# A change to a kernel

A Trainium2 kernel in raw Bass. Each change is traced through the code before it is run; then its result is given, and at the end why.

## The inputs

The reference program's inputs, by name, type and shape:

~~~text
x: float32 [6250, 256]
src: int32 [200000]
dst: int32 [200000]
L0_gnn_Wk: float32 [256, 256]
L0_gnn_bk: float32 [256]
L0_gnn_Wq: float32 [256, 256]
L0_gnn_bq: float32 [256]
L0_gnn_Wv: float32 [256, 256]
L0_gnn_bv: float32 [256]
L0_gnn_Wa: float32 [256, 256]
L0_gnn_ba: float32 [256]
L0_gnn_rel_att: float32 [8, 32, 32]
L0_gnn_rel_msg: float32 [8, 32, 32]
L0_gnn_rel_pri: float32 [8]
L0_gnn_skip: float32 []
L0_mix_kln_weight: float32 [8, 1, 32]
L0_mix_kln_bias: float32 [8, 1, 32]
L0_mix_vln_weight: float32 [8, 1, 32]
L0_mix_vln_bias: float32 [8, 1, 32]
L0_ffn_Wg: float32 [256, 8]
L0_ffn_bg: float32 [8]
L0_ffn_W1: float32 [8, 256, 1024]
L0_ffn_b1: float32 [8, 1024]
L0_ffn_W2: float32 [8, 1024, 256]
L0_ffn_b2: float32 [8, 256]
~~~

## The kernel

This version passes the check below. Parts that the changes do not touch are left out, as marked.

~~~python
from contextlib import ExitStack
import concourse.bass as bass
from concourse import mybir
F32 = mybir.dt.float32
I32 = mybir.dt.int32
U32 = mybir.dt.uint32
ALU = mybir.AluOpType
ACT = mybir.ActivationFunctionType
X = mybir.AxisListType.X
P = 128
N = 6250
E = 200000
D = 256
H = 8
DK = D // H
HALVES = D // P
NT = 50
RT = -(-N // P)
NP = NT * P
SLOTS = 8
GROUPS = 8
FAST = SLOTS * GROUPS
UNROLL = 3
BLOCKS = 13
EROWS = BLOCKS * P
SCHED = 512
SKIP = 65536.0
PASSES = -(-RT * GROUPS // UNROLL)
NEG = -1.0e30
LN_EPS = 1e-5
NE = 8
HID = 1024
HC = HID // P
TOK = 2 * P
PJ = 9
ATT = 30
SPL = 12
FFN = 12
def bcast(ap, dims):
    return ap.to_broadcast(dims)
def build(nc, a, out):
    kvd = nc.dram_tensor("kv_table", (NP, 2 * D), F32, kind="Internal").ap()
    xntd = nc.dram_tensor("xn_transposed", (NT, P, D), F32, kind="Internal").ap()
    aggd = nc.dram_tensor("aggregated", (NT, P, D), F32, kind="Internal").ap()
    rpd = nc.dram_tensor("row_pointers", ((NT + 1) * P, 1), I32, kind="Internal").ap()
    schedd = nc.dram_tensor("schedule", (SCHED, 2), I32, kind="Internal").ap()
    with ExitStack() as root:
        root.enter_context(nc.allow_non_contiguous_dma(reason="columns of a few thousand entries, once"))
        def sb(ctx, name, shape, dt=F32):
            return ctx.enter_context(nc.sbuf_tensor(name, shape, dt))
        def pb(ctx, name, shape, dt=F32):
            return ctx.enter_context(nc.psum_tensor(name, shape, dt))
        def sem(name):
            return root.enter_context(nc.semaphore(name))
        ident = sb(root, "ident", [P, P])
        ones = sb(root, "ones", [P, P])
# ... lines 57 to 71 left out
        sched = sb(att, "sched", [1, 2 * SCHED], I32)
        idx_tab = sb(att, "idx_tab", [P, NT * FAST], I32)
        neg_tab = sb(att, "neg_tab", [P, NT * FAST])
# ... lines 75 to 90 left out
        first = sb(pre, "first", [P, BLOCKS], I32)
# ... lines 92 to 107 left out
        fpos_i = sb(pre, "fpos_i", [P, SCHED // P], I32)
        fpos = sb(pre, "fpos", [P, SCHED // P])
# ... lines 110 to 117 left out
        sch_f = sb(pre, "sch_f", [P, SCHED // P, 4])
# ... lines 119 to 154 left out
        acc = sb(att, "acc", [P, NT, D])
        m_tab = sb(att, "m_tab", [P, NT, H])
        z_tab = sb(att, "z_tab", [P, NT, H])
        kv = [sb(att, f"kv{k}", [P, SLOTS, 2 * D]) for k in range(UNROLL)]
        idx = [sb(att, f"idx{k}", [P, SLOTS], I32) for k in range(UNROLL)]
        prod = sb(att, "prod", [P, SLOTS * D])
        ex = [sb(att, f"ex{k}", [P, (SLOTS + 1) * H]) for k in range(UNROLL)]
        hmax = [sb(att, f"hmax{k}", [P, H]) for k in range(UNROLL)]
        mnew = [sb(att, f"mnew{k}", [P, H]) for k in range(UNROLL)]
        zsum = [sb(att, f"zsum{k}", [P, H]) for k in range(UNROLL)]
        o_pos = sb(att, "o_pos", [P, 2])
        o_posi = sb(att, "o_posi", [P, 1], I32)
# ... lines 167 to 169 left out
        att_ps = ExitStack()
        ps_sum = [pb(att_ps, f"ps_sum{k}", [P, 512]) for k in range(UNROLL)]
        att_ps.close()
        att.close()
# ... lines 174 to 200 left out
        ffn_ps = ExitStack()
        ps_h = pb(ffn_ps, "ps_h", [P, 4, 2, TOK])
        ps_y = pb(ffn_ps, "ps_y", [P, 2, 2, D])
        ps_a = pb(ffn_ps, "ps_a", [P, 2, D])
        ps_b = pb(ffn_ps, "ps_b", [P, 512])
        names = """pool_const w_in small_in first_in dve_pre dve_prj dve_att dve_pjl dve_attl dve_spt dve_spl dve_ffl ffn_step dve_step act_pre pe_pre
            block_ready rows_in start_ready start_out end_in window_in sched_ready sched_out sched_in prep_done
            tables_ready pool_step pool_ready
            xnt_ready kvst_ready st_free xnt_out kv_out x2_free x_in0 x_in1 x_free var_ready std_ready xn_ready xt_ps hss_ready hstd_ready
            nh_ready proj_ps gram_ps x_loaded prj_stored gram_done mix_ready
            o_idx o_winin o_kvidx o_gath o_sready o_pready o_vready o_sum att_done agg_out agg_ready left
            w_ffn w_ffns fx_in fagg_in fxn_in agt_ps agt_sb res_ps var2 std2 x3_ready x3_ps x3_sb gate_ps gate_d gate_e gate_n wd_ready wdt_ps wdt_sb
            b2_ps h_ps h_sb y_ps y_used out_ready outd in_free b1_ps ffn_const""".split()
        S = {n: sem(n) for n in names}
        idx_ready = [sem(f"idx_ready{k}") for k in range(UNROLL)]
        kv_free = [sem(f"kv_free{k}") for k in range(UNROLL)]
        gathered = [sem(f"gathered{k}") for k in range(UNROLL)]
        s_ready = [sem(f"s_ready{k}") for k in range(UNROLL)]
        p_ready = [sem(f"p_ready{k}") for k in range(UNROLL)]
        v_ready = [sem(f"v_ready{k}") for k in range(UNROLL)]
        summed = [sem(f"summed{k}") for k in range(UNROLL)]
        def chain(eng, s, i=0, per=0, first=0):
            n = [0]
            def link(ins, carry=False):
                n[0] += 1
                ins.then_inc(s, 1)
                eng.wait_ge(s, i * per + first + n[0])
                if carry:
                    eng.sem_inc(S["dve_step"], 1)
            link.n = n
            return link
        src_rows = a["src"]
        dst_rows = a["dst"]
        block = root.enter_context(nc.Block())
        def gather(pool, dst_ap, table, idx_ap, bound, s):
            pool.indirect_dma_start(out=dst_ap, out_offset=None, in_=table,
                                    in_offset=bass.IndirectOffsetOnAxis(ap=idx_ap, axis=0),
                                    bounds_check=bound, oob_is_err=False).then_inc(s, 16)
        def pool_wait(pool, s, value):
            pool.wait_ge(s, value)
            pool.sem_inc(S["pool_step"], 1)
        @block.sync
        def _(sp):
            sp.dma_start(first[:, :], dst_rows.rearrange("(j q) c -> q j c", q=P)[:, :, 0]).then_inc(S["first_in"], 16)
            for n, w in enumerate(("Wq", "Wk", "Wv", "Wa")):
                sp.dma_start(w_raw[:, n], a["L0_gnn_" + w].rearrange("(c p) n -> p c n", p=P)).then_inc(S["w_in"], 16)
# ... lines 247 to 269 left out
            sp.wait_ge(S["sched_out"], 16)
            sp.dma_start(sched[:, :], schedd.rearrange("(a f) w -> a (f w)", a=1)).then_inc(S["sched_in"], 16)
            sp.wait_ge(S["prep_done"], 1)
            with sp.Fori(0, NT // 2) as i:
                sp.wait_ge(S["x_free"], i + 1)
                for b in range(2):
                    sp.dma_start(xt[:, b, :], a["x"][bass.ds((2 * i + b) * P, P), :]).then_inc(S[f"x_in{b}"], 16)
            sp.wait_ge(S["att_done"], 1)
            sp.dma_start(aggd.rearrange("t p f -> p t f"), acc[:, :, :]).then_inc(S["agg_out"], 16)
            sp.wait_ge(S["agg_out"], 16)
            sp.wait_ge(S["left"], 3)
# ... lines 281 to 288 left out
            sp.sem_inc(S["x2_free"], 1)
            def load(i):
                sp.dma_start(fagg[:, :, :], aggd[bass.ds(2 * i, 2)].rearrange("t p f -> p t f")).then_inc(S["fx_in"], 16)
                sp.dma_start(fxnt[:, :, :, :], xntd[bass.ds(2 * i, 2)].rearrange("t p (c f) -> p t c f", c=HALVES))\
                    .then_inc(S["fx_in"], 16)
                sp.dma_start(fx[:, :, :], a["x"][bass.ds(2 * i * P, TOK), :].rearrange("(t p) f -> p t f", p=P))\
                    .then_inc(S["fx_in"], 16)
            def store(i):
                sp.wait_ge(S["out_ready"], i + 1)
                sp.dma_start(out[bass.ds(2 * i * P, TOK), :].rearrange("(t p) f -> p t f", p=P), x2[:, :, :])\
                    .then_inc(S["outd"], 16)
                sp.wait_ge(S["outd"], 16 * i + 16)
                sp.sem_inc(S["x2_free"], 1)
            load(0)
            with sp.Fori(0, NT // 2 - 1) as i:
# ... lines 304 to 309 left out
        def _(pool):
            g = nc.gpsimd
            g.memset(ident[:, :], 0.0).then_inc(S["pool_const"], 1)
            g.memset(ones[:, :], 1.0).then_inc(S["pool_const"], 1)
            g.memset(rel[:, :, :, :], 0.0).then_inc(S["pool_const"], 1)
            g.iota(node_i[:, :], [[P, NT]], base=0, channel_multiplier=1).then_inc(S["pool_const"], 1)
            g.iota(slot_i[:, :], [[1, FAST]], base=0, channel_multiplier=0).then_inc(S["pool_const"], 1)
            g.iota(fpos_i[:, :], [[P, SCHED // P]], base=0, channel_multiplier=1).then_inc(S["pool_const"], 1)
            g.iota(k3_i[:, :], [[UNROLL, SCHED]], base=0, channel_multiplier=0).then_inc(S["pool_const"], 1)
            g.memset(upto[:, :], 1.0).then_inc(S["pool_const"], 1)
            g.memset(head_mask[:, :], 1.0).then_inc(S["pool_const"], 1)
# ... lines 321 to 336 left out
            for t in range(NT):
                gather(pool, window[:, t, :], src_rows, start_i[:, t:t + 1], E, S["window_in"])
            pool.sem_inc(S["st_free"], 1)
            with pool.Fori(0, NT // 2) as i:
                for b in range(2):
                    pool_wait(pool, S["xnt_ready"], 2 * i + b + 1)
                    pool.dma_start(xntd[bass.ds(2 * i + b, 1)].rearrange("t p f -> p (t f)"),
                                   xnt[:, b].rearrange("p c f -> p (c f)")).then_inc(S["xnt_out"], 16)
                    pool_wait(pool, S["kvst_ready"], 2 * i + b + 1)
                    pool.dma_start(kvd[bass.ds((2 * i + b) * P, P), :], kvst[:, b, :]).then_inc(S["kv_out"], 16)
                pool_wait(pool, S["xnt_out"], 32 * i + 32)
                pool_wait(pool, S["kv_out"], 32 * i + 32)
                pool.sem_inc(S["st_free"], 1)
            pool.wait_ge(S["mix_ready"], 1)
            for k in range(UNROLL):
                g.memset(kv[k][:, :, :], 0.0).then_inc(kv_free[k], 1)
            for s in range(SLOTS):
                g.memset(iota8[:, s:s + 1], float(s)).then_inc(S["pool_ready"], 1)
            pool.wait_ge(S["tables_ready"], 1)
            passes = pool.value_load(counts[0:1, 0:1], min_val=1, max_val=PASSES)
            with pool.Fori(0, passes) as i:
                for k in range(UNROLL):
                    pool_wait(pool, idx_ready[k], i + 1)
                    pool_wait(pool, kv_free[k], i + 1)
                    for s in range(SLOTS):
                        gather(pool, kv[k][:, s, :], kvd, idx[k][:, s:s + 1], N - 1, gathered[k])
            flag = pool.value_load(counts[0:1, 1:2], min_val=0, max_val=1)
            with pool.If(flag > 0):
                with pool.Fori(0, NT) as t:
                    n = pool.value_load(over_n[0:1, bass.ds(t, 1)], min_val=1, max_val=E // SLOTS + 1)
                    n0 = pool.value_load(over_n[0:1, bass.ds(t + NT, 1)], min_val=0, max_val=E // SLOTS + NT)
                    with pool.Fori(0, n) as i:
                        pool_wait(pool, S["o_idx"], n0 + i + 1)
                        gather(pool, o_win[:, :], src_rows, o_posi[:, 0:1], E, S["o_winin"])
                        pool_wait(pool, S["o_kvidx"], n0 + i + 1)
                        for s in range(SLOTS):
                            gather(pool, kv[0][:, s, :], kvd, idx[0][:, s:s + 1], N - 1, S["o_gath"])
            pool.sem_inc(S["left"], 1)
            pool.wait_ge(S["agg_ready"], 1)
            g.iota(topi[:, 0, :], [[1, NE]], base=0, channel_multiplier=0).then_inc(S["ffn_const"], 1)
        @block.tensor
        def _(pe):
            mm = nc.tensor.matmul
            pe.wait_ge(S["dve_pre"], 1)
            for c in range(4):
                w = min(512, EROWS - 512 * c)
                ins = mm(ps_first[:, c, 0:w], ones[:, :], spread[:, 512 * c:512 * c + w], start=True, stop=True)
            ins.then_inc(S["pe_pre"], 1)
            pe.wait_ge(S["w_in"], 64)
            pe.wait_ge(S["small_in"], 16 * 33)
            pe.wait_ge(S["dve_pre"], 2)
            for half in range(HALVES):
                cin = slice(half * P, (half + 1) * P)
                for hc in range(HALVES):
                    for n in range(3):
                        r = qdiag[:, hc] if n == 0 else rel[:, n - 1, hc]
                        ins = mm(ps_w[:, n, half * D + hc * P:half * D + (hc + 1) * P], w_raw[:, n, hc, cin], r,
                                 start=True, stop=True)
            ins.then_inc(S["pe_pre"], 1)
            for half in range(HALVES):
                cin = slice(half * P, (half + 1) * P)
                for hc in range(HALVES):
                    ins = mm(ps_small[:, half * D + hc * P:half * D + (hc + 1) * P], w_raw[:, 3, hc, cin], adiag[:, :],
                             start=True, stop=True)
            ins.then_inc(S["pe_pre"], 1)
            pe.wait_ge(S["dve_pre"], 3)
            for n in range(3):
                for hc in range(HALVES):
                    r = qdiag[:, hc] if n == 0 else rel[:, n - 1, hc]
                    ins = mm(ps_w[:, n, hc * P:(hc + 1) * P], bcast(b_col[:, n, hc:hc + 1], [P, P]), r,
                             start=True, stop=True)
            ins.then_inc(S["pe_pre"], 1)
            pe.wait_ge(S["dve_pre"], 4)
            nc.tensor.transpose(ps_small[0:NT, 0:P], deg_f[:, :], ident[:, :]).then_inc(S["pe_pre"], 1)
            pe.wait_ge(S["dve_pre"], 5)
            mm(ps_small[:, 128:128 + NT], bcast(tng[:, 0:1], [NT, P]), upto[:, :], start=True, stop=True)
            mm(ps_small[:, 192:192 + NT], bcast(tng[:, 0:1], [NT, P]), ident[0:NT, 0:NT], start=True, stop=True)
            mm(ps_small[:, 256:256 + NT], bcast(tng[:, 1:2], [NT, P]), upto[:, :], start=True, stop=True)
            mm(ps_small[:, 320:320 + NT], bcast(tng[:, 1:2], [NT, P]), ident[0:NT, 0:NT], start=True, stop=True)
            mm(ps_small[:, 384:385], bcast(tng[:, 3:4], [NT, P]), ones[0:NT, 0:1], start=True, stop=True)\
                .then_inc(S["pe_pre"], 1)
            pe.wait_ge(S["prep_done"], 1)
            mm(ps_g[:, :], zeros[:, 0:P], zeros[:, :], start=True, stop=False, skip_group_check=True).then_inc(S["gram_ps"], 1)
            with pe.Fori(0, NT // 2) as i:
                for b in range(2):
# ... lines 422 to 425 left out
                for b in range(2):
                    pe.wait_ge(S["xnt_ready"], 2 * i + b + 1)
                    for c in range(HALVES):
                        mm(ps_q[:, b, 0:D], xnt[:, b, c, :], wq[:, c, :], start=(c == 0), stop=(c == HALVES - 1))
                    for c in range(HALVES):
                        ins = mm(ps_kv[:, b, :], xnt[:, b, c, :], wkv[:, c, :], start=(c == 0), stop=(c == HALVES - 1))
                    ins.then_inc(S["proj_ps"], 1)
                for b in range(2):
                    pe.wait_ge(S["nh_ready"], 2 * i + b + 1)
                    for c in range(HALVES):
                        cs = slice(c * P, (c + 1) * P)
                        mm(ps_g[:, cs], nh[:, b, cs], nh[:, b, cs], start=False, stop=False, skip_group_check=True)
                    mm(ps_g[:, D:2 * D], ones[:, :], nh[:, b, :], start=False, stop=False,
                       skip_group_check=True).then_inc(S["gram_ps"], 1)
            pe.wait_ge(S["tables_ready"], 1)
            passes = pe.value_load(counts[0:1, 0:1], min_val=1, max_val=PASSES)
            with pe.Fori(0, passes) as i:
                for k in range(UNROLL):
                    pe.wait_ge(v_ready[k], i + 1)
                    for s in range(SLOTS):
                        ins = mm(ps_sum[k][:, 0:D], ident[:, :], kv[k][:, s, D:2 * D], start=(s == 0), stop=(s == SLOTS - 1))
                    ins.then_inc(summed[k], 1)
                    pe.wait_ge(summed[k], i + 1)
                    pe.sem_inc(kv_free[k], 1)
            flag = pe.value_load(counts[0:1, 1:2], min_val=0, max_val=1)
            with pe.If(flag > 0):
                with pe.Fori(0, NT) as t:
                    n = pe.value_load(over_n[0:1, bass.ds(t, 1)], min_val=1, max_val=E // SLOTS + 1)
                    n0 = pe.value_load(over_n[0:1, bass.ds(t + NT, 1)], min_val=0, max_val=E // SLOTS + NT)
                    with pe.Fori(0, n) as i:
                        pe.wait_ge(S["o_vready"], n0 + i + 1)
                        for s in range(SLOTS):
                            ins = mm(ps_sum[0][:, 0:D], ident[:, :], kv[0][:, s, D:2 * D], start=(s == 0), stop=(s == SLOTS - 1))
                        ins.then_inc(S["o_sum"], 1)
            pe.sem_inc(S["left"], 1)
            pe.wait_ge(S["agg_ready"], 1)
            pe.wait_ge(S["w_ffns"], 64)
            nc.tensor.transpose(ps_b[:, 0:NE * HC], b1r[:, :], ident[0:NE * HC, 0:NE * HC]).then_inc(S["b1_ps"], 1)
            pe.wait_ge(S["w_ffn"], 16 * 2 * NE)
            pe.wait_ge(S["ffn_const"], 2)
            with pe.Fori(0, NT // 2) as i:
# ... lines 467 to 473 left out
                for b in range(2):
                    for c in range(HALVES):
                        mm(ps_a[:, b, :], faggt[:, b, c, :], a_fold[:, c, :], start=(c == 0), stop=False, skip_group_check=True)
                    for c in range(HALVES):
                        ins = mm(ps_a[:, b, c * P:(c + 1) * P], fxnt[:, b, c, :], mix_w[:, c, :], start=False,
                                 stop=(c == 1), skip_group_check=True)
                ins.then_inc(S["res_ps"], 1)
                pe.wait_ge(S["x3_ready"], i + 1)
# ... lines 482 to 486 left out
                for b in range(2):
                    for c in range(HALVES):
                        ins = mm(ps_b[:, 64 + b * NE:64 + (b + 1) * NE], x3t[:, c, b * P:(b + 1) * P], wg[:, c, :],
                                 start=(c == 0), stop=(c == HALVES - 1), skip_group_check=True)
                ins.then_inc(S["gate_ps"], 1)
                def up(e):
                    for q in range(HC // 2):
                        pe.wait_ge(S["h_sb"], 32 * i + 4 * e + q + 1)
                        for j in range(2):
                            c0 = (2 * q + j) * P
                            for c in range(HALVES):
                                ins = mm(ps_h[:, q, j, :], w1[:, e, c, c0:c0 + P], x3t[:, c, :],
                                         start=(c == 0), stop=(c == HALVES - 1), skip_group_check=True)
                        ins.then_inc(S["h_ps"], 1)
                def down(e):
                    pe.wait_ge(S["h_sb"], 32 * i + 4 * (e + 1) + 4)
                    pe.wait_ge(S["y_used"], 8 * i + e + 1)
                    for b in range(2):
                        for c in range(HC):
                            ins = mm(ps_y[:, e % 2, b, :], hid[:, e % 2, c, b * P:(b + 1) * P], w2[:, e, c, :],
                                     start=(c == 0), stop=(c == HC - 1))
                    ins.then_inc(S["y_ps"], 1)
# ... lines 509 to 521 left out
        @block.scalar
        def _(act):
            ac = nc.scalar.activation
            act.wait_ge(S["small_in"], 16 * 33)
# ... lines 526 to 540 left out
            with act.Fori(0, passes) as i:
                for k in range(UNROLL):
                    act.wait_ge(s_ready[k], i + 1)
                    ac(ex[k][:, :], ex[k][:, :], ACT.Exp).then_inc(p_ready[k], 1)
            flag = act.value_load(counts[0:1, 1:2], min_val=0, max_val=1)
            with act.If(flag > 0):
                with act.Fori(0, NT) as t:
                    n = act.value_load(over_n[0:1, bass.ds(t, 1)], min_val=1, max_val=E // SLOTS + 1)
                    n0 = act.value_load(over_n[0:1, bass.ds(t + NT, 1)], min_val=0, max_val=E // SLOTS + NT)
                    with act.Fori(0, n) as i:
                        act.wait_ge(S["o_sready"], n0 + i + 1)
                        ac(ex[0][:, :], ex[0][:, :], ACT.Exp).then_inc(S["o_pready"], 1)
            act.sem_inc(S["left"], 1)
            act.wait_ge(S["agg_ready"], 1)
# ... lines 555 to 579 left out
        def _(dve):
# ... lines 581 to 592 left out
            dve.wait_ge(S["act_pre"], 1)
            link(ts(alpha, alpha, 1.0, None, ALU.add))
            link(v.reciprocal(alpha, alpha))
            link(ts(two_minus_alpha, alpha, -1.0, 2.0, ALU.mult, ALU.add))
            link(ts(aba[:, :], aba[:, :], alpha, None, ALU.mult))
            link(ts(pri[:, :], pri[:, :], float(DK) ** -0.5, None, ALU.mult))
            for hc in range(HALVES):
                ts(qdiag[:, hc, :], ident[:, :], pri[:, hc:hc + 1], None, ALU.mult)
            ts(adiag[:, :], ident[:, :], alpha, None, ALU.mult).then_inc(S["dve_pre"], 1)
            dve.wait_ge(S["pe_pre"], 3)
            v.tensor_copy(wq[:, :, :], ps_w[:, 0, :].rearrange("p (c n) -> p c n", c=HALVES))
# ... lines 604 to 608 left out
            for c in range(4):
                w = min(512, EROWS - 512 * c)
                ins = v.tensor_copy(firsts[:, 512 * c:512 * c + w], ps_first[:, c, 0:w])
            link(ins)
            link(v.tensor_copy(node_f[:, :], node_i[:, :]))
            with dve.Fori(0, NT) as t:
                ts(junk[:, :], firsts[:, :], node_f[:, bass.ds(t, 1)], 0.0, ALU.is_lt, ALU.add,
                   accum_out=coarse[:, bass.ds(t, 1)]).then_inc(S["dve_att"], 1)
                dve.wait_ge(S["dve_att"], t + 1)
            link(ts(block_f[:, :], coarse[:, :], -1.0, 0.0, ALU.add, ALU.max))
            v.tensor_copy(block_i[:, :], block_f[:, :]).then_inc(S["block_ready"], 1)
            dve.wait_ge(S["rows_in"], 16 * NT)
            with dve.Fori(0, NT) as t:
                ts(junk[:, 0:P], rows[:, bass.ds(t, 1), :].rearrange("p a c -> p (a c)"), node_f[:, bass.ds(t, 1)], 0.0,
                   ALU.is_lt, ALU.add, accum_out=fine[:, bass.ds(t, 1)]).then_inc(S["dve_att"], 1)
                dve.wait_ge(S["dve_att"], NT + t + 1)
            link(stt(start_f[:, :], block_f[:, :], float(P), fine[:, :], ALU.mult, ALU.add))
            v.tensor_copy(start_i[:, 0:NT], start_f[:, :]).then_inc(S["start_ready"], 1)
            dve.wait_ge(S["end_in"], 16)
            link(v.tensor_copy(end_f[:, :], end_i[:, :]))
            link(tt(deg_f[:, :], end_f[:, :], start_f[:, :], ALU.subtract))
            ts(valid[:, :], deg_f[:, :], 0.5, None, ALU.is_gt).then_inc(S["dve_pre"], 1)
            dve.wait_ge(S["pe_pre"], 5)
            link(red(tmax[:, :], ps_small[0:NT, 0:P], X, ALU.max))
            link(ts(tint[:, 0:1], tmax[:, :], float(SLOTS - 1), None, ALU.add))
            link(ts(tint[:, 1:2], tint[:, 0:1], 3, None, ALU.logical_shift_right))
            link(v.tensor_copy(tng[:, 2:3], tint[:, 1:2]))
            link(ts(tng[:, 0:1], tng[:, 2:3], 1.0, float(GROUPS), ALU.max, ALU.min))
            link(ts(tng[:, 3:4], tng[:, 2:3], -float(GROUPS), 0.0, ALU.add, ALU.max))
            ts(tng[:, 1:2], tng[:, 3:4], 1.0, None, ALU.max).then_inc(S["dve_pre"], 1)
            dve.wait_ge(S["pe_pre"], 6)
            v.tensor_copy(gend[:, :], ps_small[:, 128:128 + NT])
            v.tensor_copy(grow[:, :], ps_small[:, 192:192 + NT])
            v.tensor_copy(orow[:, 0:NT], ps_small[:, 256:256 + NT])
            link(v.tensor_copy(orow[:, NT:2 * NT], ps_small[:, 320:320 + NT]))
            v.tensor_copy(over_n[:, 0:NT], orow[0:1, NT:2 * NT])
            link(tt(over_n[:, NT:2 * NT], orow[0:1, 0:NT], orow[0:1, NT:2 * NT], ALU.subtract))
            link(v.tensor_copy(fpos[:, :], fpos_i[:, :]))
            for c in range(SCHED // P):
                link(ts(junk[:, 0:RT], gend[:, 0:RT], fpos[:, c:c + 1], 0.0, ALU.is_le, ALU.add,
                        accum_out=sch_f[:, c, 0:1]))
                link(stt(junk[:, 0:RT], gend[:, 0:RT], fpos[:, c:c + 1], grow[:, 0:RT], ALU.is_le, ALU.mult,
                         accum_out=sch_f[:, c, 1:2]))
                link(tt(sch_f[:, c, 2:3], fpos[:, c:c + 1], sch_f[:, c, 1:2], ALU.subtract))
            link(ts(sch_f[:, :, 2], sch_f[:, :, 2], float(GROUPS - 1), None, ALU.min))
            link(stt(sch_f[:, :, 3], sch_f[:, :, 0], float(GROUPS), sch_f[:, :, 2], ALU.mult, ALU.add))
            v.tensor_copy(sch_i[:, :, 0], sch_f[:, :, 0])
            v.tensor_copy(sch_i[:, :, 1], sch_f[:, :, 3]).then_inc(S["sched_ready"], 1)
            link(v.tensor_copy(k3_f[:, :], k3_i[:, :]))
            link(ts(junk[0:1, 0:SCHED], k3_f[:, :], gend[0:1, RT - 1:RT], 0.0, ALU.is_lt, ALU.add, accum_out=cnt_f[:, 0:1]))
            link(ts(cnt_f[:, 1:2], ps_small[0:1, 384:385], 0.5, None, ALU.is_gt))
            link(v.tensor_copy(counts[:, 0:2], cnt_f[:, 0:2]))
            link(v.tensor_copy(slot_f[:, :], slot_i[:, :]))
            neg3 = neg_tab[:, :].rearrange("p (t s) -> p t s", t=NT)
            link(tt(neg3, bcast(slot_f[:, :].unsqueeze(1), [P, NT, FAST]), bcast(deg_f[:, :].unsqueeze(2), [P, NT, FAST]),
                    ALU.is_ge))
            dve.wait_ge(S["window_in"], 16 * NT)
            link(stt(idx_tab[:, :], neg_tab[:, :], SKIP, window[:, :, :].rearrange("p t s -> p (t s)"), ALU.mult, ALU.add))
            link(ts(neg_tab[:, :], neg_tab[:, :], NEG, None, ALU.mult))
            dve.wait_ge(S["sched_in"], 16)
            link(v.memset(zeros[:, :], 0.0))
            dve.sem_inc(S["x_free"], 1)
            dve.sem_inc(S["prep_done"], 1)
            pairs = range(2)
            with dve.Fori(0, NT // 2) as i:
                pl = chain(dve, S["dve_pjl"], i, PJ)
                for b in pairs:
                    dve.wait_ge(S[f"x_in{b}"], 16 * i + 16)
                    ins = v.bn_stats(st6[:, b, :], xt[:, b, :])
                pl(ins, carry=True)
                for b in pairs:
                    v.bn_aggr(mv[:, b, :], st6[:, b, :]).then_inc(S["var_ready"], 1)
# ... lines 681 to 686 left out
                dve.wait_ge(S["xn_ready"], 2 * i + 2)
                dve.sem_inc(S["x_free"], 1)
                xn4 = xn[:, :, :].rearrange("p b (h d) -> p b h d", h=H)
                for b in pairs:
                    ins = red(hsum[:, b, :], xn4[:, b], X, ALU.add)
                pl(ins)
                pl(ts(hsum[:, :, :], hsum[:, :, :], 1.0 / DK, None, ALU.mult))
                for b in pairs:
                    ins = tt(xc[:, b, :].rearrange("p (h d) -> p h d", h=H), xn4[:, b],
# ... lines 696 to 701 left out
                dve.wait_ge(S["hstd_ready"], 2 * i + 2)
                pl(ts(hss[:, :, :], hss[:, :, :], LN_EPS, None, ALU.add))
                pl(v.reciprocal(hr[:, :, :], hss[:, :, :]))
                dve.wait_ge(S["gram_ps"], 2 * i + 1)
# ... lines 706 to 708 left out
                for b in pairs:
                    dve.wait_ge(S["proj_ps"], 2 * i + b + 1)
                    tt(qtab[:, bass.ds(2 * i + b, 1), :].rearrange("p a f -> p (a f)"), ps_q[:, b, 0:D], bias[:, 0:D], ALU.add)
                    dve.wait_ge(S["st_free"], i + 1)
                    tt(kvst[:, b, :], ps_kv[:, b, :], bias[:, D:3 * D], ALU.add).then_inc(S["kvst_ready"], 1)
                assert pl.n[0] == PJ, pl.n[0]
            dve.wait_ge(S["gram_ps"], NT + 1)
            for c in range(HALVES):
# ... lines 717 to 720 left out
                link(tt(mtmp[:, 0, :], ps_g[:, cs], vln_wb[:, cs], ALU.mult))
                link(ts(mtmp[:, 0, :], mtmp[:, 0, :], kln_wc[:, c:c + 1], None, ALU.mult))
                link(stt(mtmp[:, 1, :], vln_bb[:, cs], t_col[:, c:c + 1], mtmp[:, 0, :], ALU.mult, ALU.add))
                link(tt(mtmp[:, 2, :], sums, vln_wb[:, cs], ALU.mult))
                link(stt(mtmp[:, 3, :], vln_bb[:, cs], float(N), mtmp[:, 2, :], ALU.mult, ALU.add))
                link(stt(mtmp[:, 0, :], mtmp[:, 3, :], kln_bc[:, c:c + 1], mtmp[:, 1, :], ALU.mult, ALU.add))
                link(stt(mtmp[:, 1, :], mtmp[:, 0, :], 1.0 / N, head_mask[:, :], ALU.mult, ALU.mult))
                link(stt(mix_w[:, c, :], ident[:, :], two_minus_alpha, mtmp[:, 1, :], ALU.mult, ALU.add))
            dve.wait_ge(S["st_free"], NT // 2 + 1)
            dve.sem_inc(S["mix_ready"], 1)
            v.memset(m_tab[:, :, :], NEG)
            v.memset(z_tab[:, :, :], 0.0)
            v.memset(o_win[:, :], 0)
            link(v.memset(acc[:, :, :], 0.0))
            dve.sem_inc(S["tables_ready"], 1)
            def column(tab, t, w):
                return tab[:, bass.ds(t, 1), :].rearrange("p a f -> p (a f)")
            def stage(k, w, first):
                v.tensor_copy(idx[k][:, :], idx_tab[:, bass.ds(w * SLOTS, SLOTS)]).then_inc(idx_ready[k], 1)
            def scores(ln, k, t, neg, done):
                e3 = ex[k][:, 0:SLOTS * H].rearrange("p (s h) -> p s h", s=SLOTS)
                m = column(m_tab, t, H)
                ln(tt(prod[:, :].rearrange("p (s f) -> p s f", s=SLOTS), kv[k][:, :, 0:D],
                      bcast(qtab[:, bass.ds(t, 1), :], [P, SLOTS, D]), ALU.mult))
                ln(red(ex[k][:, 0:SLOTS * H], prod[:, :].rearrange("p (a d) -> p a d", d=DK), X, ALU.add))
                ln(tt(e3, e3, bcast(neg.unsqueeze(2), [P, SLOTS, H]), ALU.add))
                ln(red(hmax[k][:, :], e3.rearrange("p s h -> p h s"), X, ALU.max))
                ln(tt(mnew[k][:, :], hmax[k][:, :], m, ALU.max))
                tt(ex[k][:, SLOTS * H:], m, mnew[k][:, :], ALU.subtract)
                ln(tt(e3, e3, bcast(mnew[k][:, :].unsqueeze(1), [P, SLOTS, H]), ALU.subtract))
                ts(m, mnew[k][:, :], 1.0, None, ALU.mult).then_inc(done, 1)
            def weigh(ln, k, t, ready, value, done):
                e3 = ex[k][:, 0:SLOTS * H].rearrange("p (s h) -> p s h", s=SLOTS)
                z = column(z_tab, t, H)
                v4 = kv[k][:, :, D:2 * D].rearrange("p s (h d) -> p s h d", h=H)
                dve.wait_ge(ready, value)
                tt(v4, v4, bcast(e3.unsqueeze(3), [P, SLOTS, H, DK]), ALU.mult).then_inc(done, 1)
                red(zsum[k][:, :], e3.rearrange("p s h -> p h s"), X, ALU.add)
                ln(tt(z, z, ex[k][:, SLOTS * H:], ALU.mult))
                ln(tt(z, z, zsum[k][:, :], ALU.add))
            def add_up(ln, k, t, ready, value):
                o = column(acc, t, D)
                o3 = o.rearrange("p (h d) -> p h d", h=H)
                ln(tt(o3, o3, bcast(ex[k][:, SLOTS * H:].unsqueeze(2), [P, H, DK]), ALU.mult))
                dve.wait_ge(ready, value)
                ln(tt(o, o, ps_sum[k][:, 0:D], ALU.add))
            def entry(f):
                t = dve.value_load(sched[0:1, bass.ds(2 * f, 1)], min_val=0, max_val=NT - 1)
                w = dve.value_load(sched[0:1, bass.ds(2 * f + 1, 1)], min_val=0, max_val=NT * GROUPS - 1)
                return t, w
            passes = dve.value_load(counts[0:1, 0:1], min_val=1, max_val=PASSES)
            for k in range(UNROLL):
                w = dve.value_load(sched[0:1, 2 * k + 1:2 * k + 2], min_val=0, max_val=NT * GROUPS - 1)
                stage(k, w, True)
            with dve.Fori(0, passes) as i:
                ln = chain(dve, S["dve_attl"], i, ATT)
                ent = [entry(i * UNROLL + k) for k in range(UNROLL)]
                nxt = [entry(i * UNROLL + UNROLL + k)[1] for k in range(UNROLL)]
                def front(k):
                    t, w = ent[k]
                    dve.wait_ge(gathered[k], 16 * SLOTS * i + 16 * SLOTS)
                    scores(ln, k, t, neg_tab[:, bass.ds(w * SLOTS, SLOTS)], s_ready[k])
                    stage(k, nxt[k], False)
                    dve.wait_ge(s_ready[k], i + 1)
                def back(k):
                    weigh(ln, k, ent[k][0], p_ready[k], i + 1, v_ready[k])
                def total(k):
                    add_up(ln, k, ent[k][0], summed[k], i + 1)
                front(0)
                front(1)
                back(0)
                front(2)
                back(1)
                total(0)
                back(2)
                total(1)
                total(2)
                assert ln.n[0] == ATT, ln.n[0]
            flag = dve.value_load(counts[0:1, 1:2], min_val=0, max_val=1)
            with dve.If(flag > 0):
                with dve.Fori(0, NT) as t:
                    n = dve.value_load(over_n[0:1, bass.ds(t, 1)], min_val=1, max_val=E // SLOTS + 1)
                    n0 = dve.value_load(over_n[0:1, bass.ds(t + NT, 1)], min_val=0, max_val=E // SLOTS + NT)
                    lt = chain(dve, S["dve_spt"], t, 2)
                    lt(ts(o_pos[:, 0:1], start_f[:, bass.ds(t, 1)], float(FAST), None, ALU.add))
                    lt(ts(o_pos[:, 1:2], deg_f[:, bass.ds(t, 1)], -float(FAST), None, ALU.add), carry=True)
                    with dve.Fori(0, n) as i:
                        ln = chain(dve, S["dve_spl"], n0 + i, SPL)
                        v.tensor_copy(o_posi[:, :], o_pos[:, 0:1]).then_inc(S["o_idx"], 1)
                        ln(ts(o_msk[:, 0, :], iota8[:, :], o_pos[:, 1:2], None, ALU.is_ge))
                        ts(o_msk[:, 1, :], o_msk[:, 0, :], NEG, None, ALU.mult)
                        dve.wait_ge(S["o_winin"], 16 * (n0 + i) + 16)
                        stt(idx[0][:, :], o_msk[:, 0, :], SKIP, o_win[:, :], ALU.mult, ALU.add).then_inc(S["o_kvidx"], 1)
                        ts(o_pos[:, 0:1], o_pos[:, 0:1], float(SLOTS), None, ALU.add)
                        ln(ts(o_pos[:, 1:2], o_pos[:, 1:2], -float(SLOTS), None, ALU.add))
                        dve.wait_ge(S["o_gath"], 16 * SLOTS * (n0 + i) + 16 * SLOTS)
                        scores(ln, 0, t, o_msk[:, 1, :], S["o_sready"])
                        weigh(ln, 0, t, S["o_pready"], n0 + i + 1, S["o_vready"])
                        add_up(ln, 0, t, S["o_sum"], n0 + i + 1)
                        assert ln.n[0] == SPL, ln.n[0]
            link(ts(z_tab[:, :, :], z_tab[:, :, :], 0.5, None, ALU.max))
            link(v.reciprocal(z_tab[:, :, :], z_tab[:, :, :]))
            link(tt(z_tab[:, :, :], z_tab[:, :, :], bcast(valid[:, :].unsqueeze(2), [P, NT, H]), ALU.mult))
            acc4 = acc[:, :, :].rearrange("p t (h d) -> p (t h) d", h=H)
            link(tt(acc4, acc4, bcast(z_tab[:, :, :].rearrange("p t h -> p (t h)").unsqueeze(2), [P, NT * H, DK]), ALU.mult))
            dve.sem_inc(S["att_done"], 1)
            dve.wait_ge(S["agg_ready"], 1)
            dve.wait_ge(S["ffn_const"], 2)
            dve.wait_ge(S["w_ffns"], 64)
            link(v.tensor_copy(iotae[:, :], topi[:, 0, :]))
            dve.sem_inc(S["y_used"], 2)
            dve.sem_inc(S["ffn_step"], 1)
            with dve.Fori(0, NT // 2) as i:
                ln = chain(dve, S["dve_ffl"], i, FFN)
# ... lines 835 to 837 left out
                ln(tt(x2[:, :, :], ps_a[:, :, :], fx[:, :, :], ALU.add))
                dve.sem_inc(S["in_free"], 1)
                ln(tt(x2[:, :, :], x2[:, :, :], bcast(aba[:, :].unsqueeze(1), [P, 2, D]), ALU.add))
                for b in pairs:
                    ins = v.bn_stats(fst[:, b, :], x2[:, b, :])
                ln(ins, carry=True)
                v.bn_aggr(fmv[:, 0, :], fst[:, 0, :])
                v.bn_aggr(fmv[:, 1, :], fst[:, 1, :]).then_inc(S["var2"], 1)
# ... lines 846 to 851 left out
                ln(tt(lg[:, :, :], ps_b[:, 64:64 + 2 * NE].rearrange("p (b e) -> p b e", b=2),
                      bcast(bgb[:, :].unsqueeze(1), [P, 2, NE]), ALU.add), carry=True)
                for b in pairs:
                    ins = v.max(top[:, b, :], lg[:, b, :])
# ... lines 856 to 882 left out
def kernel(**inputs):
# ... lines 884 to 895 left out
    dram = {k: nc.dram_tensor(k, v.shape, mybir.dt.from_np(v.dtype), kind="ExternalInput").ap() for k, v in arrays.items()}
    out = nc.dram_tensor("out", (NP, D), F32, kind="ExternalOutput").ap()
# ... lines 898 to 901 left out
~~~

## The check

Each version is built for the chip and then run in the instruction-level simulator with its race detector on. The run must end, and the outputs must be finite and agree with the reference within bounds. A version can fail by a data race, a semaphore race, a deadlock, NaN or inf, wrong values, a read of memory that it has not written, or a refusal by the build. The simulator fills memory that was never written with NaN and refuses most reads of bytes that still belong to an earlier tile.

## Change 1, to the kernel above

~~~diff
--- before.py
+++ after.py
@@ -213,7 +213,6 @@
             b2_ps h_ps h_sb y_ps y_used out_ready outd in_free b1_ps ffn_const""".split()
         S = {n: sem(n) for n in names}
         idx_ready = [sem(f"idx_ready{k}") for k in range(UNROLL)]
-        kv_free = [sem(f"kv_free{k}") for k in range(UNROLL)]
         gathered = [sem(f"gathered{k}") for k in range(UNROLL)]
         s_ready = [sem(f"s_ready{k}") for k in range(UNROLL)]
         p_ready = [sem(f"p_ready{k}") for k in range(UNROLL)]
@@ -349,15 +348,16 @@
                 pool.sem_inc(S["st_free"], 1)
             pool.wait_ge(S["mix_ready"], 1)
             for k in range(UNROLL):
-                g.memset(kv[k][:, :, :], 0.0).then_inc(kv_free[k], 1)
+                g.memset(kv[k][:, :, :], 0.0).then_inc(S["pool_ready"], 1)
             for s in range(SLOTS):
                 g.memset(iota8[:, s:s + 1], float(s)).then_inc(S["pool_ready"], 1)
+            pool.wait_ge(S["pool_ready"], UNROLL + SLOTS)
             pool.wait_ge(S["tables_ready"], 1)
             passes = pool.value_load(counts[0:1, 0:1], min_val=1, max_val=PASSES)
             with pool.Fori(0, passes) as i:
                 for k in range(UNROLL):
                     pool_wait(pool, idx_ready[k], i + 1)
-                    pool_wait(pool, kv_free[k], i + 1)
+                    pool_wait(pool, summed[k], i + 1)
                     for s in range(SLOTS):
                         gather(pool, kv[k][:, s, :], kvd, idx[k][:, s:s + 1], N - 1, gathered[k])
             flag = pool.value_load(counts[0:1, 1:2], min_val=0, max_val=1)
@@ -438,6 +438,8 @@
                     mm(ps_g[:, D:2 * D], ones[:, :], nh[:, b, :], start=False, stop=False,
                        skip_group_check=True).then_inc(S["gram_ps"], 1)
             pe.wait_ge(S["tables_ready"], 1)
+            for k in range(UNROLL):
+                mm(ps_sum[k][:, 0:D], ones[:, :], acc[:, 0, :], start=True, stop=True).then_inc(summed[k], 1)
             passes = pe.value_load(counts[0:1, 0:1], min_val=1, max_val=PASSES)
             with pe.Fori(0, passes) as i:
                 for k in range(UNROLL):
@@ -445,8 +447,6 @@
                     for s in range(SLOTS):
                         ins = mm(ps_sum[k][:, 0:D], ident[:, :], kv[k][:, s, D:2 * D], start=(s == 0), stop=(s == SLOTS - 1))
                     ins.then_inc(summed[k], 1)
-                    pe.wait_ge(summed[k], i + 1)
-                    pe.sem_inc(kv_free[k], 1)
             flag = pe.value_load(counts[0:1, 1:2], min_val=0, max_val=1)
             with pe.If(flag > 0):
                 with pe.Fori(0, NT) as t:
@@ -643,14 +643,14 @@
             link(v.tensor_copy(orow[:, NT:2 * NT], ps_small[:, 320:320 + NT]))
             v.tensor_copy(over_n[:, 0:NT], orow[0:1, NT:2 * NT])
             link(tt(over_n[:, NT:2 * NT], orow[0:1, 0:NT], orow[0:1, NT:2 * NT], ALU.subtract))
-            link(v.tensor_copy(fpos[:, :], fpos_i[:, :]))
+            link(ts(fpos[:, :], fpos_i[:, :], -1.0, None, ALU.add))
             for c in range(SCHED // P):
                 link(ts(junk[:, 0:RT], gend[:, 0:RT], fpos[:, c:c + 1], 0.0, ALU.is_le, ALU.add,
                         accum_out=sch_f[:, c, 0:1]))
                 link(stt(junk[:, 0:RT], gend[:, 0:RT], fpos[:, c:c + 1], grow[:, 0:RT], ALU.is_le, ALU.mult,
                          accum_out=sch_f[:, c, 1:2]))
                 link(tt(sch_f[:, c, 2:3], fpos[:, c:c + 1], sch_f[:, c, 1:2], ALU.subtract))
-            link(ts(sch_f[:, :, 2], sch_f[:, :, 2], float(GROUPS - 1), None, ALU.min))
+            link(ts(sch_f[:, :, 2], sch_f[:, :, 2], float(GROUPS - 1), 0.0, ALU.min, ALU.max))
             link(stt(sch_f[:, :, 3], sch_f[:, :, 0], float(GROUPS), sch_f[:, :, 2], ALU.mult, ALU.add))
             v.tensor_copy(sch_i[:, :, 0], sch_f[:, :, 0])
             v.tensor_copy(sch_i[:, :, 1], sch_f[:, :, 3]).then_inc(S["sched_ready"], 1)
@@ -735,7 +735,7 @@
             dve.sem_inc(S["tables_ready"], 1)
             def column(tab, t, w):
                 return tab[:, bass.ds(t, 1), :].rearrange("p a f -> p (a f)")
-            def stage(k, w, first):
+            def stage(k, w):
                 v.tensor_copy(idx[k][:, :], idx_tab[:, bass.ds(w * SLOTS, SLOTS)]).then_inc(idx_ready[k], 1)
             def scores(ln, k, t, neg, done):
                 e3 = ex[k][:, 0:SLOTS * H].rearrange("p (s h) -> p s h", s=SLOTS)
@@ -761,43 +761,34 @@
             def add_up(ln, k, t, ready, value):
                 o = column(acc, t, D)
                 o3 = o.rearrange("p (h d) -> p h d", h=H)
+                dve.wait_ge(ready, value)
                 ln(tt(o3, o3, bcast(ex[k][:, SLOTS * H:].unsqueeze(2), [P, H, DK]), ALU.mult))
-                dve.wait_ge(ready, value)
                 ln(tt(o, o, ps_sum[k][:, 0:D], ALU.add))
-            def entry(f):
-                t = dve.value_load(sched[0:1, bass.ds(2 * f, 1)], min_val=0, max_val=NT - 1)
-                w = dve.value_load(sched[0:1, bass.ds(2 * f + 1, 1)], min_val=0, max_val=NT * GROUPS - 1)
-                return t, w
+            def tile_of(f):
+                return dve.value_load(sched[0:1, bass.ds(2 * f + 2, 1)], min_val=0, max_val=NT - 1)
+            def place_of(f):
+                return dve.value_load(sched[0:1, bass.ds(2 * f + 3, 1)], min_val=0, max_val=NT * GROUPS - 1)
             passes = dve.value_load(counts[0:1, 0:1], min_val=1, max_val=PASSES)
             for k in range(UNROLL):
-                w = dve.value_load(sched[0:1, 2 * k + 1:2 * k + 2], min_val=0, max_val=NT * GROUPS - 1)
-                stage(k, w, True)
+                stage(k, dve.value_load(sched[0:1, 2 * k + 3:2 * k + 4], min_val=0, max_val=NT * GROUPS - 1))
+            link(v.memset(ex[UNROLL - 1][:, :], 0.0))
             with dve.Fori(0, passes) as i:
                 ln = chain(dve, S["dve_attl"], i, ATT)
-                ent = [entry(i * UNROLL + k) for k in range(UNROLL)]
-                nxt = [entry(i * UNROLL + UNROLL + k)[1] for k in range(UNROLL)]
-                def front(k):
-                    t, w = ent[k]
+                tile = [dve.value_load(sched[0:1, bass.ds(2 * UNROLL * i + 2 * k, 1)], min_val=0, max_val=NT - 1)
+                        for k in range(UNROLL + 1)]
+                place = [place_of(i * UNROLL + k) for k in range(2 * UNROLL)]
+                for k in range(UNROLL):
                     dve.wait_ge(gathered[k], 16 * SLOTS * i + 16 * SLOTS)
-                    scores(ln, k, t, neg_tab[:, bass.ds(w * SLOTS, SLOTS)], s_ready[k])
-                    stage(k, nxt[k], False)
+                    scores(ln, k, tile[k + 1], neg_tab[:, bass.ds(place[k] * SLOTS, SLOTS)], s_ready[k])
+                    stage(k, place[UNROLL + k])
+                    add_up(ln, (k - 1) % UNROLL, tile[k], summed[(k - 1) % UNROLL], i + (1 if k == 0 else 2))
                     dve.wait_ge(s_ready[k], i + 1)
-                def back(k):
-                    weigh(ln, k, ent[k][0], p_ready[k], i + 1, v_ready[k])
-                def total(k):
-                    add_up(ln, k, ent[k][0], summed[k], i + 1)
-                front(0)
-                front(1)
-                back(0)
-                front(2)
-                back(1)
-                total(0)
-                back(2)
-                total(1)
-                total(2)
+                    weigh(ln, k, tile[k + 1], p_ready[k], i + 1, v_ready[k])
                 assert ln.n[0] == ATT, ln.n[0]
+            add_up(link, UNROLL - 1, tile_of(passes * UNROLL - 1), summed[UNROLL - 1], passes + 1)
             flag = dve.value_load(counts[0:1, 1:2], min_val=0, max_val=1)
             with dve.If(flag > 0):
+                dve.wait_ge(S["pool_ready"], UNROLL + SLOTS)
                 with dve.Fori(0, NT) as t:
                     n = dve.value_load(over_n[0:1, bass.ds(t, 1)], min_val=1, max_val=E // SLOTS + 1)
                     n0 = dve.value_load(over_n[0:1, bass.ds(t + NT, 1)], min_val=0, max_val=E // SLOTS + NT)
~~~

### Trace

1. The hunks, in order.
   - The `kv_free` semaphores go.
   - Pool: the `kv[k]` memsets now count on `pool_ready`; Pool waits for `UNROLL + SLOTS` = 11; gathers wait on `summed[k] >= i + 1`.
   - PE: three new matmuls, `ones` by `acc[:, 0, :]`, into `ps_sum[k]`, each incrementing `summed[k]`; the in-loop wait and the `kv_free` increment go.
   - Schedule: `fpos` becomes position minus 1, with a lower clamp of 0 on the group.
   - DVE: `stage` loses an argument; in `add_up` the wait precedes the scaling; the entry loaders are re-indexed; `ex[2]` is zeroed; the loop is reordered so that `add_up` lags one slot; a closing `add_up` follows the loop; the overflow branch waits on `pool_ready`.

2. Schedule table. Entry e now describes position e-1.
   - Entry 0 has `fpos` = -1. Every `gend` is at least 1, because `tng[:, 0:1]` is clamped to at least 1, so the tile count is 0 and the row sum is 0. The group is -1, and `ALU.min, ALU.max` with 7 and 0 makes it 0. Tile 0, place 0: a legal dummy.
   - Entry 1 is position 0, tile 0, group 0.
   - Positions past the end give tile 49 and a group up to 7, so place is at most 399. That fits the loader bounds.
   - `ts` from int32 `fpos_i` to F32 with an fp32 immediate is legal, since the engine converts stream elements; the values are far below 2^24.

3. Loader indices.
   - Before the loop, `sched[0:1, 2 * k + 3:2 * k + 4]` is the place of entry k+1, position k.
   - In the loop, `tile[k]` reads column 6i+2k: entry 3i+k, position 3i+k-1. So `tile[k + 1]` is position 3i+k, the one scored, and `tile[k]` is the preceding one, the one added up.
   - `place[k]` is position 3i+k; `place[3 + k]` is position 3(i+1)+k, the one staged.
   - At the maximum, `PASSES` = ceil(392/3) = 131 and i = 130: `place_of(395)` reads column 793 of 1024.
   - After the loop, f = 3·passes-1 gives column 6·passes, entry 3·passes, position 3·passes-1: the last. The maximum column is 786. All agree.

4. Link counts. `scores` calls `ln` six times, `weigh` twice, `add_up` twice: 10 per slot, 30 per pass, equal to `ATT`. The overflow body has 2 + 6 + 2 + 2 = 12 = `SPL`. The new `link` calls stand outside loops, and the counter advances with each, so their own waits follow.

5. Does `summed` have the right value at each wait?
   - The initial matmul brings each to 1; PE pass i brings it to i+2.
   - DVE pass 0, slot 0: `summed[2] >= 1`, met by the initial matmul. Slot 1: `summed[0] >= 2`, pass 0's sum. Slot 2: `summed[1] >= 2`.
   - Pass 5, slot 0: `summed[2] >= 6`, set by PE pass 4. Slots 1 and 2 want 7, set by PE pass 5.
   - After the loop: `passes + 1`, set by PE pass passes-1.
   - Every increment is from one PE stream in order, so no other increment can satisfy a threshold early.

6. Is there a wait cycle?
   - `summed[0] >= i+2` needs `v_ready[0] >= i+1`, given by `weigh(0)` in slot 0, before slot 1's `add_up`. `summed[2] >= i+1` at slot 0 needs the previous pass's `weigh(2)`.
   - Pool's pass i needs `idx_ready[k] >= i+1`, staged in pass i-1 or before the loop, and `summed[k] >= i+1`, from PE pass i-1 or the initial matmul.
   - The initial matmul needs only `tables_ready`, which DVE gives after `st_free`; Pool provides that before it waits for `mix_ready`. No cycle forms.

7. Removed `kv_free`: which orders did it carry?
   - Memset before first gather: now `pool.wait_ge(S["pool_ready"], UNROLL + SLOTS)`, where 3 + 8 increments equal 11 and thus need every one. Consecutive Pool instructions are not a barrier, so this wait is needed, and it is there.
   - PE reads of `kv[k]` before the next gather: `ins.then_inc(summed[k], 1)` sits on the eighth matmul. The Trainium skill's TensorE page says matmuls complete in program order, so all eight reads are finished.
   - DVE's read of K and rewrite of V precede `v_ready[k]`, which PE awaited. The chain reaches Pool.

8. New matmuls: operands and memory.
   - `ones` [128,128] and `acc[:, 0, :]` [128,256] are F32 in SBUF; the output [128,256] F32 is 1 KiB of one bank.
   - `acc` is written by `link(v.memset(acc[:, :, :], 0.0))`, completed before `tables_ready`, for which PE waits. The product is zero.
   - Could these matmuls hit a bank still being read under an older name? DVE's reads of `ps_q`, `ps_kv` and `ps_g` precede the linked memset. ScalarE's projection lines are left out; PE itself has already waited on `xnt_ready` and `nh_ready`, and DVE on `hstd_ready`. Nothing printed shows an open reader.

9. Does DVE write `acc` tile 0 while PE still reads it? The first write is slot 0's `add_up`, behind `dve.wait_ge(ready, value)` on `summed[2] >= 1`. That is the third initial matmul; the two earlier ones have completed. Moving the wait above the scaling closes exactly this.

10. First trip's dummy add. `ex[2]` is zeroed and linked, `acc` tile 0 is 0, `ps_sum[2]` is 0: 0·0 + 0 is finite. Without that memset the correction columns would have been unwritten; they are written.

11. PSUM reuse in the loop.
    - PE pass i writes `ps_sum[k]` after `v_ready[k] >= i+1`.
    - For k=2, the read of pass i-1 happens in slot 0 of pass i, linked, before `weigh(2)`. For k=0 and 1 the read is in slots 1 and 2 of pass i-1.
    - Each tensor is 512 F32, a full bank, so neighbouring slots do not share one.

12. Running-softmax order.
    - `add_up` for slot k-1 uses `ex[k-1]`'s correction, finished by ScalarE before the previous `weigh` passed `p_ready`. `ex[2]` is rewritten only in slot 2 of the next pass, after slot 0 used it.
    - `acc` is scaled and added in position order; `m_tab` and `z_tab` also advance in position order.
    - `dve.wait_ge(s_ready[k], i + 1)` now follows `add_up`, which touches neither `m` nor `ex[k]`. It still precedes the next score's read of `m`.

13. Staging. `idx[k]` is overwritten only after `gathered[k] >= 128i + 128`, when all eight gathers landed in full.

14. Leaving the loop. The overflow gather into `kv[0]` waits on `o_kvidx`, given by DVE after the closing `add_up`, hence after PE's last sum. `iota8` is covered by the new wait for 11. `att_done` follows the linked final additions, so `acc` is complete before the store. Whether an unprinted line also waits on `pool_ready` cannot be seen.

15. Weighing. Indices, counts, thresholds, buffer reuse and the dummy entry all agree. The riskiest new access is PE's read of `acc[:, 0, :]` against DVE's first write to it, closed by the wait moved to the front of `add_up`. The residual risk lies in unprinted ScalarE reads of aliased PSUM and unprinted `pool_ready` waits. The version is expected to pass.

Verdict before the run: it passes the check (chance of passing: 84 in 100).

### Result

The version passed the check.

## Why change 1 passed

A near version failed with a data race:

~~~text
RaceCondition: Single-core race (core 0)
WRITE(acc) without proper synchronization with prior op READ(acc) which is PE instruction #486, but this WRITE is only synchronized with PE instructions through #484.
Prior Instruction I-872 :  PE Matmult out=[dt.float32@ps_sum2_set:[[512, 128], [1, 256]]] in=[dt.float32@acc_set:[[12800, 128], [1, 256]], dt.float32@ones_set:[[128, 128], [1, 128]]] start_tensor_calc=True stop_tensor_calc=True tile_size=(128, 128) tile_position=(0, 0)  update:S[summed2]++1
[cut]
~~~

From that version to this one:

~~~diff
--- before.py
+++ after.py
@@ -762,6 +762,6 @@
                 o = column(acc, t, D)
                 o3 = o.rearrange("p (h d) -> p h d", h=H)
+                dve.wait_ge(ready, value)
                 ln(tt(o3, o3, bcast(ex[k][:, SLOTS * H:].unsqueeze(2), [P, H, DK]), ALU.mult))
-                dve.wait_ge(ready, value)
                 ln(tt(o, o, ps_sum[k][:, 0:D], ALU.add))
             def tile_of(f):
~~~

The place where this version could most easily break is the new read of `acc` by PE. The lines `mm(ps_sum[k][:, 0:D], ones[:, :], acc[:, 0, :], start=True, stop=True).then_inc(summed[k], 1)` read tile 0 three times, once per `k`. DVE's first `add_up`, in slot 0 of pass 0, scales that tile in place (entry 0 names tile 0).

What keeps it right is `dve.wait_ge(ready, value)` standing before the scaling. There it asks for `summed[2]` at 1, which the third matmul gives on completion.

The near version differs only in that the wait follows the scaling. Its message names the PE matmul that reads `acc` and updates `summed2`, PE #486, and a WRITE(acc) known only to follow PE through #484. That write is likely the scaling in `add_up`. The #484 is likely the first new matmul: before slot 0 DVE waits on `gathered[0]`, and Pool issues those gathers after `pool_wait(pool, summed[k], i + 1)` for `k` = 0, so only `summed[0]` reaches DVE by that path.

In the kernel before the change no printed PE line reads `acc`, so the later wait was harmless. The deciding rule is from the code and the message: a write must be ordered after another engine's last read of those bytes, here by the wait for the semaphore of that read.

The trace in hindsight. The forecast was right. Step 9 decided it: it asked whether DVE writes `acc` tile 0 while PE still reads it, and closed that with the wait on `summed[2] >= 1` before the scaling. The near version's message confirms that this wait is needed. Recounting gives 30 links per pass and 12 in the overflow body, columns 793 and 786 at most, place at most 399, and `summed[2]` at 6 after PE pass 4, all as the trace has them. Step 8's doubt about ScalarE reads of aliased PSUM and step 14's doubt about other `pool_ready` waits rested on left-out lines. The pass settles both for the simulator, not for a chip.

To carry over. When a change makes another engine read a buffer that is later updated in place, check that the updating engine waits for the last of those reads before its first write, and not merely before the first use of the reader's result.
